# A change to a kernel

A Trainium2 kernel in raw Bass. Each change is traced through the code before it is run; then its result is given, and at the end why.

## The inputs

From the reference program:

~~~python
kernel_name = 'mk_xattn_seq_d2_seqx_r4_2eff22'
~~~

The reference program's inputs, by name, type and shape:

~~~text
x: float32 [64, 256, 256]
ctx_1024: float32 [64, 77, 256]
L0_xattn_trans_W: float32 [512, 256]
L0_xattn_trans_b: float32 [256]
L1_xattn_Wq: float32 [3, 256, 256]
L1_xattn_bq: float32 [3, 256]
L1_xattn_Wk: float32 [3, 256, 256]
L1_xattn_bk: float32 [3, 256]
L1_xattn_Wv: float32 [3, 256, 256]
L1_xattn_bv: float32 [3, 256]
L1_xattn_gamma: float32 [3, 256]
L1_xattn_beta: float32 [3, 256]
L1_xattn_Wff: float32 [3, 256, 256]
L1_xattn_bff: float32 [3, 256]
~~~

## The kernel

This version passes the check below. Parts that the changes do not touch are left out, as marked.

~~~python
from contextlib import ExitStack
import numpy as np
import concourse.bass as bass
from concourse import mybir
ALU = mybir.AluOpType
ACT = mybir.ActivationFunctionType
AX = mybir.AxisListType
F32 = mybir.dt.float32
F32R = mybir.dt.float32r
BF16 = mybir.dt.bfloat16
P = 128
LAYERS = 3
HEADS = 4
EPS = 1e-8
LEAK = 0.2
COL_BQ, COL_BK, COL_GAMMA, COL_BETA, COL_BFF, COL_BT = 0, 1, 2, 3, 4, 5
HEAD_OF_SLOT = [0, 2, 1, 3]
ISSUE_ORDER = [0, 2, 1, 3]
def build_program(nc, x_t, ctx_t, ctx_n, w_align, w_qkvf, columns, bv_row, identity, out_t):
    batches, D, S = x_t.shape
    T_CTX = ctx_n.shape[1]
    DT = D // P
    ST = S // P
    DH = D // HEADS
    ROUNDS = batches // 2
    CTX_PAD = T_CTX + T_CTX % 2
    VH = DH + 1
    assert D == 2 * P and S == 2 * P and DH == 64 and batches % 2 == 0 and T_CTX < P
    CHAINS = range(2)
    with ExitStack() as ctx:
        def sb(name, shape, dt=F32):
            return ctx.enter_context(nc.sbuf_tensor(name, shape, dt))
        def sb2(name, shape, dt=F32):
            return [sb(f"{name}_{c}", shape, dt) for c in "ab"]
        def sem(name):
            return ctx.enter_context(nc.semaphore(name))
        def sem2(name):
            return [sem(f"{name}_{c}") for c in "ab"]
        stage_w = sb("stage_w", [P, 2, 4, D])
        wa_hi = sb("wa_hi", [P, 2 * DT, D], F32R)
        wa_lo = sb("wa_lo", [P, 2 * DT, D], F32R)
# ... lines 42 to 58 left out
        ct_hi = sb2("ct_hi", [P, DT, CTX_PAD], F32R)
        ct_lo = sb2("ct_lo", [P, DT, CTX_PAD], F32R)
        cn = sb2("cn", [P, D])
        c_sum = sb2("c_sum", [P, 1])
# ... lines 63 to 67 left out
        align_pt = sb2("align_pt", [P, S])
        cw = sb2("cw", [P, D])
        th = sb2("th", [P, DT, S])
# ... lines 71 to 77 left out
        keep_k = sb2("keep_k", [P, ST])
        keep_bf = sb2("keep_bf", [P, ST], BF16)
# ... lines 80 to 105 left out
        ps = [ctx.enter_context(nc.psum_tensor(f"ps_{c}", [P, 4, 512], F32)) for c in "ab"]
# ... lines 107 to 109 left out
        w_split = sem("w_split")
        const_rd = sem("const_rd")
        bias_rd = sem("bias_rd")
        pad_rd = sem("pad_rd")
        batch_in = sem2("batch_in")
        out_sent = sem2("out_sent")
        al_sc_mm, al_cw_mm, al_pt_mm, al_x_mm = (sem2(s) for s in ("al_sc_mm", "al_cw_mm", "al_pt_mm", "al_x_mm"))
        nat_mm, q_mm, k_mm, row_mm = (sem2(s) for s in ("nat_mm", "q_mm", "k_mm", "row_mm"))
        va_mm, vb_mm = (sem2(s) for s in ("va_mm", "vb_mm"))
        sc_mm, pt_mm, av_mm, zt_mm, ff_mm = (sem2(s) for s in ("sc_mm", "pt_mm", "av_mm", "zt_mm", "ff_mm"))
        al_e_rd, cw_rd, th_rd = (sem2(s) for s in ("al_e_rd", "cw_rd", "th_rd"))
        nat_rd, q_rd, kraw_rd, p_rd = (sem2(s) for s in ("nat_rd", "q_rd", "kraw_rd", "p_rd"))
        pta_rd, lnt_rd, u_rd = (sem2(s) for s in ("pta_rd", "lnt_rd", "u_rd"))
        x_split, ct_split, csum_rd = (sem2(s) for s in ("x_split", "ct_split", "csum_rd"))
        al_max_rd, al_rs_rd, al_p_rd, al_pt_rd = (sem2(s) for s in ("al_max_rd", "al_rs_rd", "al_p_rd", "al_pt_rd"))
        keepq_rd, keepk_rd, row_rd, none_rd = (sem2(s) for s in ("keepq_rd", "keepk_rd", "row_rd", "none_rd"))
        keepv_rd, vcol_rd, max_rd, ptd_rd = (sem2(s) for s in ("keepv_rd", "vcol_rd", "max_rd", "ptd_rd"))
        rsum_rd, rscale_rd, att_rd, res_rd, bn_rd = (sem2(s) for s in ("rsum_rd", "rscale_rd", "att_rd", "res_rd", "bn_rd"))
        va_rd, vb_rd = (sem2(s) for s in ("va_rd", "vb_rd"))
        mv_rd, var_rd, stde_rd, rstd_rd, z_rd = (sem2(s) for s in ("mv_rd", "var_rd", "stde_rd", "rstd_rd", "z_rd"))
        lnhi_rd, ffl_rd, enc_rd, enchi_rd, final_rd = (sem2(s) for s in ("lnhi_rd", "ffl_rd", "enc_rd", "enchi_rd", "final_rd"))
        lnlo_rd, enclo_rd = (sem2(s) for s in ("lnlo_rd", "enclo_rd"))
        k_rd = [sem2(f"k{m}_rd") for m in range(DT)]
        std_rd = sem2("std_rd")
        def nth(it, l, j=1, per=1):
            return it * (LAYERS * per) + (l * per + j)
        def nth_vb(it, l):
            return it * (LAYERS - 1) + l
        def key_blocks(l):
            return [(0, T_CTX)] if l == 0 else [(s * P, P) for s in range(ST)]
        def bank2(c, b):
            return ps[c][:, b].rearrange("p (m s) -> p m s", m=2)
        BANK_Q, BANK_NATURAL, BANK_ROW = 0, 2, 3
        BANK_K = [[1, 1]] + [[1, 2]] * (LAYERS - 1)
        BANK_VA, BANK_VB, BANK_ZT, BANK_FF = 3, 0, 0, 3
        BANK_OF_TURN = [1, 2, 0, 3]
        BANK_MIX = 1
        BANK_AL_SCORES, BANK_AL_CW = 1, 2
        BANK_AL_X = [2, 0]
        def run_steps(fori, do):
            A, B = 0, 1
            def tail(c, l, it):
                return dict(first=["spread"], keys=["center"], scores_a=["norm", "norm_parts"], values_b=["feed"], turn_a=["leak_a"],
                            turn_b=["leak_b", "encode"]), c, l, it
            def align(c, it):
                return dict(natural=["align_scores"], values_b=["align_turn"],
                            turn_a=["align_out"], turn_b=["align_encode"]), c, 0, it
            def split(c, it):
                return dict(turn_b=["align_split"]), c, 0, it
            def attention(c, l, it, *between):
                head = ["natural", "queries", "keys", "values_a"] if l else ["keys", "natural", "queries", "values_a"]
                def others(name):
                    for places, c2, l2, it2 in between:
                        for other in places.get(name, []):
                            do(other, c2, it2, l2)
                for name in head + ["scores_a", "scores_b", "values_b", "turn_a", "turn_b", "mix"]:
                    do(name, c, it, l)
                    if name == head[0]:
                        others("first")
                    others(name)
            def alone(*groups):
                for places, c, l, it in groups:
                    for names in places.values():
                        for name in names:
                            do(name, c, it, l)
            def chain_round(it_b, it_a, first, last):
                attention(A, 0, it_a, *([] if first else [tail(B, 0, it_b)]))
                if first:
                    alone(tail(A, 0, it_a))
                else:
                    attention(B, 1, it_b, tail(A, 0, it_a))
                attention(A, 1, it_a, *([split(B, it_a)] if first else [tail(B, 1, it_b), split(B, it_a)]))
                if first:
                    alone(tail(A, 1, it_a))
                else:
                    attention(B, 2, it_b, tail(A, 1, it_a))
                coming = [] if last else [split(A, it_a + 1)]
                attention(A, 2, it_a, *([] if first else [tail(B, 2, it_b)]), align(B, it_a), *coming)
                attention(B, 0, it_a, *([tail(A, 2, it_a)] if last else [tail(A, 2, it_a), align(A, it_a + 1)]))
            alone(split(A, 0), align(A, 0))
            chain_round(None, 0, True, False)
            with fori(0, ROUNDS - 2) as it:
                chain_round(it, it + 1, False, False)
            chain_round(ROUNDS - 2, ROUNDS - 1, False, True)
            alone(tail(B, 0, ROUNDS - 1))
            for l in (1, 2):
                attention(B, l, ROUNDS - 1)
                alone(tail(B, l, ROUNDS - 1))
        block = ctx.enter_context(nc.Block())
        W_LOADS = 1 + LAYERS
        @block.sync
        def _(sp):
            def load(c, b):
                sp.dma_start(xt[c][:], x_t[b].rearrange("(k p) s -> p k s", p=P)).then_inc(batch_in[c], 16)
                sp.dma_start(ct[c][:, :, 0:T_CTX], ctx_t[b].rearrange("(k p) s -> p k s", p=P)).then_inc(batch_in[c], 16)
                sp.dma_start(cn[c][0:T_CTX, :], ctx_n[b]).then_inc(batch_in[c], 16)
            sp.dma_start(cols[:], columns).then_inc(const_in, 16)
            sp.dma_start(ident[:], identity).then_inc(const_in, 16)
            sp.dma_start(bv[0:1], bv_row).then_inc(const_in, 16)
            sp.dma_start(bv[32:33], bv_row).then_inc(const_in, 16)
            sp.dma_start(stage_w[:, 0], w_align.rearrange("(k p) n -> p k n", p=P)).then_inc(w_in[0], 16)
            for c in CHAINS:
                load(c, c)
            n = 1
            for l in range(LAYERS):
                for pair in range(2):
                    if n >= 2:
                        sp.wait_ge(w_split, 2 * (n - 1))
                    sp.dma_start(stage_w[:, n % 2].rearrange("p (w k) n -> p w k n", w=2),
                                 w_qkvf[l, 2 * pair:2 * pair + 2].rearrange("w (k p) n -> p w k n", p=P)).then_inc(w_in[n % 2], 16)
                    n += 1
            sp.dma_start(wk0[:], w_qkvf[0, 1].rearrange("(k p) n -> p k n", p=P)).then_inc(wk0_in, 16)
            def next_batch(c, it):
                sp.wait_ge(enc_rd[c], nth(it, 0, DT, DT))
                sp.wait_ge(k_mm[c], nth(it, 0, DT, DT))
                sp.wait_ge(va_mm[c], nth(it, 0))
                load(c, (it + 1) * 2 + c)
            def store(c, it):
                sp.wait_ge(final_rd[c], DT * it + DT)
                sp.dma_start(out_t[it * 2 + c].rearrange("(k p) s -> p k s", p=P), final[c][:]).then_inc(out_sent[c], 16)
            A, B = CHAINS
            next_batch(A, 0)
            store(A, 0)
            next_batch(B, 0)
            with sp.Fori(0, ROUNDS - 2) as it:
                next_batch(A, it + 1)
                store(B, it)
                store(A, it + 1)
                next_batch(B, it + 1)
            store(B, ROUNDS - 2)
            store(A, ROUNDS - 1)
            store(B, ROUNDS - 1)
            for c in CHAINS:
                sp.wait_ge(out_sent[c], 16 * ROUNDS)
        @block.tensor
        def _(pe):
            def three(out, a_hi, a_lo, b_hi, b_lo, first, last):
                pe.matmul(out, a_hi, b_hi, start=first, stop=False)
                pe.matmul(out, a_hi, b_lo, start=False, stop=False)
                return pe.matmul(out, a_lo, b_hi, start=False, stop=last)
            def project(out, l, w, m, hi, lo):
                for k in range(DT):
                    mm = three(out[:, m, :], w_hi[:, l, w, k, m * P:(m + 1) * P], w_lo[:, l, w, k, m * P:(m + 1) * P],
                               hi[:, k, :], lo[:, k, :], k == 0, k == DT - 1)
                return mm
            def align_scores(c, it, l):
                pe.wait_ge(batch_in[c], it * 48 + 48)
                pe.wait_ge(att_rd[c], nth(it, 0, 0, ST))
                for s in range(ST):
                    for k in range(DT):
                        mm = pe.matmul(ps[c][:, BANK_AL_SCORES, s * P:s * P + T_CTX], xt[c][:, k, s * P:(s + 1) * P],
                                       ct[c][:, k, 0:T_CTX], start=k == 0, stop=k == DT - 1)
                mm.then_inc(al_sc_mm[c], 1)
                pe.wait_ge(ct_split[c], 2 * it + 2)
                for k in range(DT):
                    mm = three(ps[c][0:T_CTX, BANK_AL_CW, 0:D], ct_hi[c][:, k, 0:T_CTX], ct_lo[c][:, k, 0:T_CTX],
                               wa_hi[:, DT + k, :], wa_lo[:, DT + k, :], k == 0, k == DT - 1)
                mm.then_inc(al_cw_mm[c], 1)
            def align_turn(c, it, l):
                pe.wait_ge(al_p_rd[c], it + 1)
                for s in range(ST):
                    mm = pe.transpose(ps[c][0:T_CTX, BANK_AL_SCORES, s * P:(s + 1) * P], align_p[c][:, s, :], ident[:])
                mm.then_inc(al_pt_mm[c], 1)
            def align_out(c, it, l):
                pe.wait_ge(x_split[c], 2 * it + 2)
                pe.wait_ge(cw_rd[c], it + 1)
                for m in range(DT):
                    if m == 1:
                        pe.wait_ge(lnt_rd[c], nth(it, 0, 0, DT))
                    for k in range(DT):
                        three(ps[c][:, BANK_AL_X[m], 0:S], wa_hi[:, k, m * P:(m + 1) * P], wa_lo[:, k, m * P:(m + 1) * P],
                              xt_hi[c][:, k, :], xt_lo[c][:, k, :], k == 0, False)
                pe.wait_ge(al_pt_rd[c], it + 1)
                for m in range(DT):
                    pe.matmul(ps[c][:, BANK_AL_X[m], 0:S], cw[c][0:T_CTX, m * P:(m + 1) * P], align_pt[c][0:T_CTX, :],
                              start=False, stop=True).then_inc(al_x_mm[c], 1)
            def natural(c, it, l):
                pe.wait_ge(enc_rd[c], nth(it, l, DT, DT))
                if l == 0:
                    pe.wait_ge(th_rd[c], DT * it + DT)
                else:
                    pe.wait_ge(att_rd[c], nth(it, l, 0, ST))
                for s in range(ST):
                    for m in range(DT):
                        mm = pe.transpose(bank2(c, BANK_NATURAL)[:, s, m * P:(m + 1) * P], enc_t[c][:, m, s * P:(s + 1) * P], ident[:])
                mm.then_inc(nat_mm[c], 1)
            def queries(c, it, l):
                pe.wait_ge(enchi_rd[c], nth(it, l, DT, DT))
                pe.wait_ge(enclo_rd[c], nth(it, l, DT, DT))
                if l > 0:
                    pe.wait_ge(lnt_rd[c], nth(it, l, 0, DT))
                for m in range(DT):
                    mm = project(bank2(c, BANK_Q), l, 0, m, enc_hi[c], enc_lo[c])
                mm.then_inc(q_mm[c], 1)
            def keys(c, it, l):
                def row():
                    pe.wait_ge(u_rd[c], nth(it, l, 0))
                    pe.wait_ge(keepk_rd[c], 2 * nth(it, l))
                    for b, (t, n) in enumerate(key_blocks(l)):
                        mm = pe.matmul(ps[c][:, BANK_ROW, t:t + n], keep_bf[c][0:n, b:b + 1].broadcast_to([n, P]), ident_bf[0:n, 0:n],
                                       start=True, stop=True)
                    mm.then_inc(row_mm[c], 1)
                if l == 0:
                    pe.wait_ge(al_pt_rd[c], it + 1)
                    for m in range(DT):
                        for k in range(DT):
                            mm = pe.matmul(bank2(c, BANK_K[l][m])[:, m, 0:T_CTX], wk0[:, k, m * P:(m + 1) * P], ct[c][:, k, 0:T_CTX],
                                           start=k == 0, stop=k == DT - 1)
                        mm.then_inc(k_mm[c], 1)
                    row()
                else:
                    project(bank2(c, BANK_K[l][0]), l, 1, 0, enc_hi[c], enc_lo[c]).then_inc(k_mm[c], 1)
                    row()
                    pe.wait_ge(nat_rd[c], nth(it, l))
                    project(bank2(c, BANK_K[l][1]), l, 1, 1, enc_hi[c], enc_lo[c]).then_inc(k_mm[c], 1)
            def value_block(c, l, b, bank, half_of_bank):
                t, n = key_blocks(l)[b]
# ... lines 327 to 331 left out
                return pe.matmul(out, ones_r[:, 0:n], bv_split[:, l, :], start=False, stop=True)
            def values_a(c, it, l):
                pe.wait_ge(row_rd[c], nth(it, l))
                value_block(c, l, 0, BANK_VA, 0).then_inc(va_mm[c], 1)
            def values_b(c, it, l):
                if l > 0:
                    pe.wait_ge(p_rd[c], nth(it, l, 2, 2 * HEADS))
                    value_block(c, l, 1, BANK_VB, 0).then_inc(vb_mm[c], 1)
            def scores(c, it, l, s):
                n = T_CTX if l == 0 else S
                for j in ISSUE_ORDER:
                    h = HEAD_OF_SLOT[j]
                    if s == 0 and h % 2 == 0:
                        pe.wait_ge(q_rd[c], nth(it, l, h // 2 + 1, DT))
                        pe.wait_ge(k_rd[h // 2][c], nth(it, l))
                    rows = slice(DH * (h % 2), DH * (h % 2) + DH)
                    mm = pe.matmul(bank2(c, 2 * s + j // 2)[:, j % 2, 0:n], qt[c][rows, h // 2, s * P:(s + 1) * P],
                                   kt[c][rows, h // 2, 0:n], start=True, stop=True)
                    if j % 2 == 1:
                        mm.then_inc(sc_mm[c], 1)
            def scores_a(c, it, l):
                pe.wait_ge(q_rd[c], nth(it, l, DT, DT))
                pe.wait_ge(kraw_rd[c], nth(it, l, 1, DT))
                scores(c, it, l, 0)
            def scores_b(c, it, l):
                pe.wait_ge(nat_rd[c], nth(it, l))
                pe.wait_ge(kraw_rd[c], nth(it, l, DT, DT))
                pe.wait_ge(va_rd[c], nth(it, l))
                scores(c, it, l, 1)
            def turn(c, it, l, slots):
                for j in slots:
# ... lines 363 to 365 left out
                    for b, (t, n) in enumerate(key_blocks(l)):
                        for s in range(ST):
                            mm = pe.transpose(bank2(c, BANK_OF_TURN[j])[0:n, b, s * P:(s + 1) * P], prob[c][:, s, j, t:t + n], ident[:])
                    mm.then_inc(pt_mm[c], 1)
            def turn_a(c, it, l):
                turn(c, it, l, (0, 1))
            def turn_b(c, it, l):
                turn(c, it, l, (2, 3))
            def mix(c, it, l):
                pe.wait_ge(vcol_rd[c], nth(it, l))
                pe.wait_ge(va_rd[c], nth(it, l))
# ... lines 377 to 379 left out
                for s in range(ST):
                    for j in range(HEADS):
# ... lines 382 to 384 left out
                        for b, (t, n) in enumerate(blocks):
                            mm = pe.matmul(ps[c][:, BANK_MIX + s, h * VH:(h + 1) * VH], prob_t[c][0:n, j, b, s * P:(s + 1) * P],
                                           v[c][0:n, b, h, :], start=b == 0, stop=b == len(blocks) - 1)
                    mm.then_inc(av_mm[c], 1)
            def norm(c, it, l):
                for s in range(ST):
                    pe.wait_ge(z_rd[c], nth(it, l, s + 1, ST))
                    for m in range(DT):
                        mm = pe.transpose(bank2(c, BANK_ZT)[:, m, s * P:(s + 1) * P], z[c][:, s, m * P:(m + 1) * P], ident[:])
                mm.then_inc(zt_mm[c], 1)
            def feed(c, it, l):
                pe.wait_ge(lnhi_rd[c], nth(it, l, DT, DT))
                pe.wait_ge(lnlo_rd[c], nth(it, l, DT, DT))
                for m in range(DT):
                    mm = project(bank2(c, BANK_FF), l, 3, m, ln_hi[c], ln_lo[c])
                mm.then_inc(ff_mm[c], 1)
            steps = dict(align_scores=align_scores, align_turn=align_turn, align_out=align_out,
                         natural=natural, queries=queries, keys=keys, values_a=values_a, values_b=values_b, scores_a=scores_a,
                         scores_b=scores_b, turn_a=turn_a, turn_b=turn_b, mix=mix,
                         norm=norm, feed=feed)
            pe.wait_ge(const_in, 64)
            pe.wait_ge(const_rd, 4)
            pe.wait_ge(bias_rd, 3)
            pe.wait_ge(w_split, 2 * (1 + 2 * LAYERS))
            pe.wait_ge(wk0_in, 16)
            run_steps(pe.Fori, lambda name, c, it, l: steps[name](c, it, l) if name in steps else None)
        @block.scalar
        def _(act):
            def col(kind, l, m):
                return cols[:, kind, l, m:m + 1]
            def align_scores(c, it, l):
                act.wait_ge(al_max_rd[c], it + 1)
                for s in range(ST):
                    act.activation(align_e[c][:, s, :], ps[c][:, BANK_AL_SCORES, s * P:s * P + T_CTX], ACT.Exp,
                                   bias=align_nmax[c][:, s:s + 1], accum_out=align_sum[c][:, s:s + 1]).then_inc(al_e_rd[c], 1)
                act.wait_ge(al_cw_mm[c], it + 1)
                act.activation(cw[c][0:T_CTX, :], ps[c][0:T_CTX, BANK_AL_CW, 0:D], ACT.Copy).then_inc(cw_rd[c], 1)
            def enc_high(c, it, l):
                for m in range(DT):
                    act.wait_ge(enc_rd[c], nth(it, l, m + 1, DT))
                    act.activation(enc_hi[c][:, m, :], enc_t[c][:, m, :], ACT.Copy).then_inc(enchi_rd[c], 1)
            def align_out(c, it, l):
                for m in range(DT):
                    act.wait_ge(al_x_mm[c], DT * it + m + 1)
                    act.activation(th[c][:, m, :], ps[c][:, BANK_AL_X[m], 0:S], ACT.Tanh, bias=col(COL_BT, 0, m)).then_inc(th_rd[c], 1)
            def align_encode(c, it, l):
                enc_high(c, it, 0)
            def natural(c, it, l):
                act.wait_ge(nat_mm[c], nth(it, l))
                for s in range(ST):
                    ins = act.activation(enc_n[c][:, s, :], bank2(c, BANK_NATURAL)[:, s, :], ACT.Copy, accum_out=enc_sum[c][:, s:s + 1])
                ins.then_inc(nat_rd[c], 1)
            def queries(c, it, l):
                for m in range(DT):
                    act.wait_ge(q_mm[c], nth(it, l))
                    act.activation(qt[c][:, m, :], bank2(c, BANK_Q)[:, m, :], ACT.Relu, bias=bq_scaled[:, l, m:m + 1],
                                   scale=float(DH) ** -0.5).then_inc(q_rd[c], 1)
            def keys(c, it, l):
                n = T_CTX if l == 0 else S
                act.wait_ge(row_mm[c], nth(it, l))
                for m in range(DT):
                    act.wait_ge(k_rd[m][c], nth(it, l, 0))
                act.activation(keep_row[c][:, 0:n], ps[c][:, BANK_ROW, 0:n], ACT.Copy, accum_out=any_keep[c][:]).then_inc(row_rd[c], 1)
                for m in range(DT):
                    act.wait_ge(k_mm[c], nth(it, l, m + 1 if l else DT, DT))
                    act.activation(kt_raw[c][:, m, 0:n], bank2(c, BANK_K[l][m])[:, m, 0:n], ACT.Relu, bias=col(COL_BK, l, m)
                                   ).then_inc(kraw_rd[c], 1)
            def values_a(c, it, l):
                n = key_blocks(l)[0][1]
                act.wait_ge(keepv_rd[c], nth(it, l))
                act.wait_ge(va_mm[c], nth(it, l))
                act.activation(v[c][0:n, 0, :, 0:DH], bank2(c, BANK_VA)[0:n, 0, :].rearrange("p (h d) -> p h d", h=HEADS), ACT.Relu,
                               scale=keep_v[c][0:n, 0:1]).then_inc(va_rd[c], 1)
# ... lines 458 to 464 left out
            def scores_a(c, it, l):
                exps(c, it, l, 0, (0,))
            def scores_b(c, it, l):
                exps(c, it, l, 0, (1, 2, 3))
            def values_b(c, it, l):
                exps(c, it, l, 1, range(HEADS))
            def turn(c, it, l, j):
                n, nb = (T_CTX, 1) if l == 0 else (P, ST)
                act.wait_ge(pt_mm[c], nth(it, l, j + 1, HEADS))
                act.activation(prob_t[c][0:n, j, 0:nb, :], bank2(c, BANK_OF_TURN[j])[0:n, 0:nb, :], ACT.Copy).then_inc(pta_rd[c], 1)
            def turn_a(c, it, l):
                turn(c, it, l, 0)
            def turn_b(c, it, l):
                turn(c, it, l, 2)
            def norm(c, it, l):
                act.wait_ge(zt_mm[c], nth(it, l))
                for m in range(DT):
                    act.activation(ln_t[c][:, m, :], bank2(c, BANK_ZT)[:, m, :], ACT.Identity, bias=col(COL_BETA, l, m),
                                   scale=col(COL_GAMMA, l, m)).then_inc(lnt_rd[c], 1)
            def encode(c, it, l):
                if l < LAYERS - 1:
                    enc_high(c, it, l + 1)
            def align_split(c, it, l):
                act.wait_ge(batch_in[c], it * 48 + 48)
                act.wait_ge(al_x_mm[c], DT * it)
                act.activation(xt_hi[c][:], xt[c][:], ACT.Copy).then_inc(x_split[c], 1)
            def feed(c, it, l):
                act.wait_ge(ff_mm[c], nth(it, l))
                for m in range(DT):
                    ins = act.activation(ff[c][:, m, :], bank2(c, BANK_FF)[:, m, :], ACT.Identity, bias=col(COL_BFF, l, m))
                ins.then_inc(u_rd[c], 1)
            steps = dict(align_split=align_split, align_scores=align_scores, align_out=align_out, align_encode=align_encode, natural=natural, keys=keys, queries=queries,
                         values_a=values_a, scores_a=scores_a, scores_b=scores_b, values_b=values_b, turn_a=turn_a, turn_b=turn_b, norm=norm, feed=feed, encode=encode)
            act.wait_ge(const_in, 64)
            act.wait_ge(const_rd, 4)
            run_steps(act.Fori, lambda name, c, it, l: steps[name](c, it, l) if name in steps else None)
        @block.gpsimd
        def _(pool):
            def spread(c, it, l):
                pool.wait_ge(var_rd[c], nth(it, l, 2, ST))
                pool.tensor_tensor(std[c][:], var[c][:], half[:], ALU.pow).then_inc(std_rd[c], 1)
            def align_split(c, it, l):
                pool.wait_ge(x_split[c], 2 * it + 1)
                pool.tensor_tensor(xt_lo[c][:], xt[c][:], xt_hi[c][:].bitcast(F32), ALU.subtract).then_inc(x_split[c], 1)
            def keys(c, it, l):
                n = T_CTX if l == 0 else S
                pool.wait_ge(kraw_rd[c], nth(it, l, 2, DT))
                pool.wait_ge(row_rd[c], nth(it, l))
                pool.tensor_tensor(kt[c][:, 1, 0:n], kt_raw[c][:, 1, 0:n], keep_row[c][:, 0:n], ALU.mult).then_inc(k_rd[1][c], 1)
            def enc_low(c, it, l):
                for m in range(DT):
                    pool.wait_ge(enchi_rd[c], nth(it, l, m + 1, DT))
                    pool.tensor_tensor(enc_lo[c][:, m, :], enc_t[c][:, m, :], enc_hi[c][:, m, :].bitcast(F32), ALU.subtract
                                       ).then_inc(enclo_rd[c], 1)
            def encode(c, it, l):
                last = l == LAYERS - 1
                if last:
                    pool.wait_ge(out_sent[c], 16 * it)
                for m in range(DT):
                    pool.wait_ge(ffl_rd[c], nth(it, l, m + 1, DT))
                    pool.tensor_tensor((final if last else enc_t)[c][:, m, :], ff[c][:, m, :], ln_t[c][:, m, :], ALU.add
                                       ).then_inc((final_rd if last else enc_rd)[c], 1)
                if not last:
                    enc_low(c, it, l + 1)
            def align_out(c, it, l):
                for m in range(DT):
                    pool.wait_ge(th_rd[c], DT * it + m + 1)
                    pool.tensor_tensor(enc_t[c][:, m, :], th[c][:, m, :], xt[c][:, m, :], ALU.add).then_inc(enc_rd[c], 1)
            def align_encode(c, it, l):
                enc_low(c, it, 0)
            pool.wait_ge(const_rd, 4)
            steps = dict(keys=keys, spread=spread, encode=encode, align_split=align_split, align_out=align_out, align_encode=align_encode)
            run_steps(pool.Fori, lambda name, c, it, l: steps[name](c, it, l) if name in steps else None)
        @block.vector
        def _(dve):
# ... lines 540 to 546 left out
            dve.tensor_copy(ident_bf[:], ident[:]).then_inc(const_rd, 1)
            dve.tensor_scalar(bq_scaled[:], cols[:, COL_BQ], float(DH) ** -0.5, None, ALU.mult).then_inc(const_rd, 1)
            dve.wait_ge(bias_rd, 1)
            dve.tensor_copy(ones_r[:], ones_f[:]).then_inc(const_rd, 1)
# ... lines 551 to 560 left out
                dve.tensor_copy(hi, stage_w[:, n % 2]).then_inc(w_split, 1)
                dve.wait_ge(w_split, 2 * n + 1)
                dve.tensor_tensor(lo, stage_w[:, n % 2], hi.bitcast(F32), ALU.subtract).then_inc(w_split, 1)
            def align_split(c, it, l):
                dve.wait_ge(batch_in[c], it * 48 + 48)
                dve.wait_ge(pad_rd, 6)
                if not (isinstance(it, int) and it == 0):
                    dve.wait_ge(va_mm[c], nth(it, 0) - LAYERS)
                dve.tensor_copy(ct_hi[c][:, :, 0:T_CTX], ct[c][:, :, 0:T_CTX]).then_inc(ct_split[c], 1)
                dve.tensor_reduce(c_sum[c][0:T_CTX], cn[c][0:T_CTX, :], AX.X, ALU.add).then_inc(csum_rd[c], 1)
                dve.wait_ge(ct_split[c], 2 * it + 1)
                dve.tensor_tensor(ct_lo[c][:, :, 0:T_CTX], ct[c][:, :, 0:T_CTX], ct_hi[c][:, :, 0:T_CTX].bitcast(F32),
                                  ALU.subtract).then_inc(ct_split[c], 1)
            def align_scores(c, it, l):
                dve.wait_ge(csum_rd[c], it + 1)
                for out in (keep_bf, keep_k):
                    dve.tensor_scalar(out[c][0:T_CTX, 0:1], c_sum[c][0:T_CTX], 0.0, None, ALU.not_equal).then_inc(keepk_rd[c], 1)
                dve.wait_ge(al_sc_mm[c], it + 1)
                dve.tensor_reduce(align_nmax[c][:], ps[c][:, BANK_AL_SCORES, 0:S].rearrange("p (s t) -> p s t", s=ST)[:, :, 0:T_CTX], AX.X,
                                  ALU.max, negate=True).then_inc(al_max_rd[c], 1)
                dve.wait_ge(al_e_rd[c], 2 * it + 2)
                dve.reciprocal(align_rsum[c][:], align_sum[c][:]).then_inc(al_rs_rd[c], 1)
                dve.wait_ge(al_rs_rd[c], it + 1)
                dve.tensor_tensor(align_p[c][:], align_e[c][:], align_rsum[c][:].unsqueeze(2).broadcast_to([P, ST, T_CTX]),
                                  ALU.mult).then_inc(al_p_rd[c], 1)
            def align_turn(c, it, l):
                dve.wait_ge(al_pt_mm[c], it + 1)
                dve.tensor_copy(align_pt[c][0:T_CTX, :], ps[c][0:T_CTX, BANK_AL_SCORES, 0:S]).then_inc(al_pt_rd[c], 1)
            def natural(c, it, l):
                dve.wait_ge(nat_rd[c], nth(it, l))
                if l > 0:
                    for out in (keep_bf, keep_k):
                        dve.tensor_scalar(out[c][:], enc_sum[c][:], 0.0, None, ALU.not_equal).then_inc(keepk_rd[c], 1)
                dve.tensor_scalar(keep_q[c][:], enc_sum[c][:], 0.0, None, ALU.not_equal).then_inc(keepq_rd[c], 1)
            def keys(c, it, l):
                n, nb, keys = (T_CTX, 1, T_CTX) if l == 0 else (P, ST, S)
                dve.wait_ge(keepk_rd[c], 2 * nth(it, l))
                dve.wait_ge(row_rd[c], nth(it, l))
                dve.tensor_scalar(none_keep[c][:], any_keep[c][:], 0.0, None, ALU.is_equal).then_inc(none_rd[c], 1)
                dve.wait_ge(kraw_rd[c], nth(it, l, 1, DT))
                dve.tensor_tensor(kt[c][:, 0, 0:keys], kt_raw[c][:, 0, 0:keys], keep_row[c][:, 0:keys], ALU.mult).then_inc(k_rd[0][c], 1)
                dve.wait_ge(none_rd[c], nth(it, l))
                dve.tensor_scalar(keep_v[c][0:n, 0:nb], keep_k[c][0:n, 0:nb], none_keep[c][0:n, 0:1], None,
# ... lines 604 to 607 left out
            def maxes(c, it, l, bank):
                n = T_CTX if l == 0 else S
                dve.wait_ge(sc_mm[c], nth(it, l, bank + 1, 2 * ST))
                dve.tensor_reduce(nmax[c][:, bank // 2, 2 * (bank % 2):2 * (bank % 2) + 2], bank2(c, bank)[:, :, 0:n],
                                  AX.X, ALU.max, negate=True).then_inc(max_rd[c], 1)
            def scores_a(c, it, l):
                maxes(c, it, l, 0)
                maxes(c, it, l, 1)
            def scores_b(c, it, l):
                maxes(c, it, l, 2)
            def values_b(c, it, l):
                maxes(c, it, l, 3)
                if l > 0:
                    dve.wait_ge(vb_mm[c], nth_vb(it, l))
                    dve.tensor_scalar(v[c][:, 1, :, 0:DH], bank2(c, BANK_VB)[:, 0, :].rearrange("p (h d) -> p h d", h=HEADS),
                                      keep_v[c][:, 1:2], 0.0, ALU.mult, ALU.max).then_inc(vb_rd[c], 1)
            def turn(c, it, l, j):
                n, nb = (T_CTX, 1) if l == 0 else (P, ST)
                dve.wait_ge(pt_mm[c], nth(it, l, j + 1, HEADS))
                dve.tensor_copy(prob_t[c][0:n, j, 0:nb, :], bank2(c, BANK_OF_TURN[j])[0:n, 0:nb, :]).then_inc(ptd_rd[c], 1)
            def turn_a(c, it, l):
                turn(c, it, l, 1)
            def turn_b(c, it, l):
                turn(c, it, l, 3)
            def stats(c, it, l, s):
                dve.wait_ge(res_rd[c], nth(it, l, s + 1, ST))
                dve.bn_stats(bn[c][:, s, :], res[c][:, s, :]).then_inc(bn_rd[c], 1)
            def variance(c, it, l, s):
                dve.wait_ge(mv_rd[c], nth(it, l, s + 1, ST))
                dve.tensor_scalar(var[c][:, s:s + 1], mv[c][:, s, 1:2], D / (D - 1.0), None, ALU.mult).then_inc(var_rd[c], 1)
            def mix(c, it, l):
                att_h = att[c][:].rearrange("p s (h d) -> p s h d", h=HEADS)
                def mixed(s):
                    return ps[c][:, BANK_MIX + s, 0:HEADS * VH].rearrange("p (h d) -> p h d", h=HEADS)
                def denominators(s):
                    dve.wait_ge(av_mm[c], nth(it, l, s + 1, ST))
                    dve.reciprocal(rsum[c][:, s], mixed(s)[:, :, DH]).then_inc(rsum_rd[c], 1)
                def factors(s):
                    dve.wait_ge(rsum_rd[c], nth(it, l, s + 1, ST))
                    dve.tensor_scalar(rscale[c][:, s], rsum[c][:, s], keep_q[c][:, s:s + 1], None, ALU.mult).then_inc(rscale_rd[c], 1)
                def attended(s):
                    dve.wait_ge(rscale_rd[c], nth(it, l, s + 1, ST))
                    dve.tensor_tensor(att_h[:, s], mixed(s)[:, :, 0:DH], rscale[c][:, s].unsqueeze(2).broadcast_to([P, HEADS, DH]),
                                      ALU.mult).then_inc(att_rd[c], 1)
                def add_input(s):
                    dve.wait_ge(att_rd[c], nth(it, l, s + 1, ST))
                    dve.tensor_tensor(res[c][:, s, :], att[c][:, s, :], enc_n[c][:, s, :], ALU.add).then_inc(res_rd[c], 1)
# ... lines 655 to 666 left out
            def spread(c, it, l):
                stats(c, it, l, 1)
                dve.wait_ge(bn_rd[c], nth(it, l, 2, ST))
                variance(c, it, l, 0)
                dve.bn_aggr(mv[c][:, 1, :], bn[c][:, 1, :]).then_inc(mv_rd[c], 1)
                variance(c, it, l, 1)
            def center(c, it, l):
                dve.wait_ge(std_rd[c], nth(it, l))
                dve.tensor_scalar(std_eps[c][:], std[c][:], EPS, None, ALU.add).then_inc(stde_rd[c], 1)
                dve.wait_ge(stde_rd[c], nth(it, l))
                dve.reciprocal(rstd[c][:], std_eps[c][:]).then_inc(rstd_rd[c], 1)
                dve.wait_ge(rstd_rd[c], nth(it, l))
                for s in range(ST):
                    dve.tensor_scalar(z[c][:, s, :], res[c][:, s, :], mv[c][:, s, 0:1], rstd[c][:, s:s + 1], ALU.subtract,
                                      ALU.mult).then_inc(z_rd[c], 1)
            def norm_parts(c, it, l):
                for m in range(DT):
                    dve.wait_ge(lnt_rd[c], nth(it, l, m + 1, DT))
                    dve.tensor_copy(ln_hi[c][:, m, :], ln_t[c][:, m, :]).then_inc(lnhi_rd[c], 1)
                    dve.wait_ge(lnhi_rd[c], nth(it, l, m + 1, DT))
                    dve.tensor_tensor(ln_lo[c][:, m, :], ln_t[c][:, m, :], ln_hi[c][:, m, :].bitcast(F32), ALU.subtract
                                      ).then_inc(lnlo_rd[c], 1)
            def leak(c, it, l, m):
                dve.wait_ge(u_rd[c], nth(it, l))
                dve.scalar_tensor_tensor(ff[c][:, m, :], ff[c][:, m, :], LEAK, ff[c][:, m, :], ALU.mult, ALU.max).then_inc(ffl_rd[c], 1)
            def leak_a(c, it, l):
                leak(c, it, l, 0)
            def leak_b(c, it, l):
                leak(c, it, l, 1)
            steps = dict(align_split=align_split, align_scores=align_scores, align_turn=align_turn,
                         natural=natural, keys=keys, spread=spread, values_b=values_b, scores_a=scores_a,
                         scores_b=scores_b, turn_a=turn_a, turn_b=turn_b, mix=mix,
                         center=center, norm_parts=norm_parts, leak_a=leak_a, leak_b=leak_b)
            run_steps(dve.Fori, lambda name, c, it, l: steps[name](c, it, l) if name in steps else None)
def columns_of(vectors):
    n, layers, d = vectors.shape
    return np.ascontiguousarray(vectors.reshape(n, layers, d // P, P).transpose(3, 0, 1, 2))
def kernel(**inputs):
# ... lines 705 to 720 left out
    aps = [nc.dram_tensor(f"in_{n}", x.shape, mybir.dt.from_np(x.dtype), kind="ExternalInput").ap() for n, x in arrays.items()]
    b, s, d = a["x"].shape
    out = nc.dram_tensor("out_t", (b, d, s), F32, kind="ExternalOutput").ap()
# ... lines 724 to 727 left out
~~~

## The check

Each version is built for the chip and then run in the instruction-level simulator with its race detector on. The run must end, and the outputs must be finite and agree with the reference within bounds. A version can fail by a data race, a semaphore race, a deadlock, NaN or inf, wrong values, a read of memory that it has not written, or a refusal by the build. The simulator fills memory that was never written with NaN and refuses most reads of bytes that still belong to an earlier tile.

## Change 1, to the kernel above

~~~diff
--- before.py
+++ after.py
@@ -113,7 +113,7 @@
         pad_rd = sem("pad_rd")
         batch_in = sem2("batch_in")
         out_sent = sem2("out_sent")
-        al_sc_mm, al_cw_mm, al_pt_mm, al_x_mm = (sem2(s) for s in ("al_sc_mm", "al_cw_mm", "al_pt_mm", "al_x_mm"))
+        al_sc_mm, al_pt_mm, al_x_mm = (sem2(s) for s in ("al_sc_mm", "al_pt_mm", "al_x_mm"))
         nat_mm, q_mm, k_mm, row_mm = (sem2(s) for s in ("nat_mm", "q_mm", "k_mm", "row_mm"))
         va_mm, vb_mm = (sem2(s) for s in ("va_mm", "vb_mm"))
         sc_mm, pt_mm, av_mm, zt_mm, ff_mm = (sem2(s) for s in ("sc_mm", "pt_mm", "av_mm", "zt_mm", "ff_mm"))
@@ -133,6 +133,10 @@
         std_rd = sem2("std_rd")
         def nth(it, l, j=1, per=1):
             return it * (LAYERS * per) + (l * per + j)
+        def first_batch(it):
+            return isinstance(it, int) and it == 0
+        def last_batch(it):
+            return isinstance(it, int) and it == ROUNDS - 1
         def nth_vb(it, l):
             return it * (LAYERS - 1) + l
         def key_blocks(l):
@@ -144,27 +148,33 @@
         BANK_VA, BANK_VB, BANK_ZT, BANK_FF = 3, 0, 0, 3
         BANK_OF_TURN = [1, 2, 0, 3]
         BANK_MIX = 1
-        BANK_AL_SCORES, BANK_AL_CW = 1, 2
+        BANK_AL_SCORES = 1
         BANK_AL_X = [2, 0]
+        AL_CW = slice(D, 2 * D)
         def run_steps(fori, do):
             A, B = 0, 1
             def tail(c, l, it):
-                return dict(first=["spread"], keys=["center"], scores_a=["norm", "norm_parts"], values_b=["feed"], turn_a=["leak_a"],
-                            turn_b=["leak_b", "encode"]), c, l, it
-            def align(c, it):
-                return dict(natural=["align_scores"], values_b=["align_turn"],
-                            turn_a=["align_out"], turn_b=["align_encode"]), c, 0, it
+                late = dict(turn_b=["leak_b", "encode"]) if l < LAYERS - 1 else dict(turn_b=["leak_b"], mix=["encode"])
+                return dict(first=["spread"], keys=["center"], scores_a=["norm", "norm_parts"], values_b=["feed"],
+                            turn_a=["leak_a"], **late), c, l, it
             def split(c, it):
                 return dict(turn_b=["align_split"]), c, 0, it
+            def align_a(it):
+                return dict(queries=["align_scores"], values_a=["align_probs"], scores_b=["align_turn", "align_x"],
+                            values_b=["align_out"], turn_b=["align_encode"]), A, 0, it
+            def align_b_attention(it):
+                return dict(values_a=["align_split"], scores_b=["align_scores"], values_b=["align_probs"],
+                            turn_a=["align_turn"]), B, 0, it
+            def align_b_output(it):
+                return dict(scores_b=["align_x"], values_b=["align_out"], turn_b=["align_encode"]), B, 0, it
             def attention(c, l, it, *between):
-                head = ["natural", "queries", "keys", "values_a"] if l else ["keys", "natural", "queries", "values_a"]
                 def others(name):
                     for places, c2, l2, it2 in between:
                         for other in places.get(name, []):
                             do(other, c2, it2, l2)
-                for name in head + ["scores_a", "scores_b", "values_b", "turn_a", "turn_b", "mix"]:
+                for name in ["natural", "queries", "keys", "values_a", "scores_a", "scores_b", "values_b", "turn_a", "turn_b", "mix"]:
                     do(name, c, it, l)
-                    if name == head[0]:
+                    if name == "natural":
                         others("first")
                     others(name)
             def alone(*groups):
@@ -173,20 +183,20 @@
                         for name in names:
                             do(name, c, it, l)
             def chain_round(it_b, it_a, first, last):
-                attention(A, 0, it_a, *([] if first else [tail(B, 0, it_b)]))
+                attention(A, 0, it_a, *([] if first else [tail(B, 0, it_b)]), align_b_attention(it_a))
                 if first:
                     alone(tail(A, 0, it_a))
                 else:
                     attention(B, 1, it_b, tail(A, 0, it_a))
-                attention(A, 1, it_a, *([split(B, it_a)] if first else [tail(B, 1, it_b), split(B, it_a)]))
+                attention(A, 1, it_a, *([] if first else [tail(B, 1, it_b)]))
                 if first:
                     alone(tail(A, 1, it_a))
                 else:
                     attention(B, 2, it_b, tail(A, 1, it_a))
-                coming = [] if last else [split(A, it_a + 1)]
-                attention(A, 2, it_a, *([] if first else [tail(B, 2, it_b)]), align(B, it_a), *coming)
-                attention(B, 0, it_a, *([tail(A, 2, it_a)] if last else [tail(A, 2, it_a), align(A, it_a + 1)]))
-            alone(split(A, 0), align(A, 0))
+                attention(A, 2, it_a, *([] if first else [tail(B, 2, it_b)]), align_b_output(it_a),
+                          *([] if last else [split(A, it_a + 1)]))
+                attention(B, 0, it_a, tail(A, 2, it_a), *([] if last else [align_a(it_a + 1)]))
+            alone(split(A, 0), align_a(0))
             chain_round(None, 0, True, False)
             with fori(0, ROUNDS - 2) as it:
                 chain_round(it, it + 1, False, False)
@@ -229,13 +239,13 @@
                 sp.dma_start(out_t[it * 2 + c].rearrange("(k p) s -> p k s", p=P), final[c][:]).then_inc(out_sent[c], 16)
             A, B = CHAINS
             next_batch(A, 0)
+            next_batch(B, 0)
             store(A, 0)
-            next_batch(B, 0)
             with sp.Fori(0, ROUNDS - 2) as it:
                 next_batch(A, it + 1)
                 store(B, it)
+                next_batch(B, it + 1)
                 store(A, it + 1)
-                next_batch(B, it + 1)
             store(B, ROUNDS - 2)
             store(A, ROUNDS - 1)
             store(B, ROUNDS - 1)
@@ -254,34 +264,35 @@
                 return mm
             def align_scores(c, it, l):
                 pe.wait_ge(batch_in[c], it * 48 + 48)
-                pe.wait_ge(att_rd[c], nth(it, 0, 0, ST))
+                pe.wait_ge(ct_split[c], 2 * it + 2)
+                pe.wait_ge(att_rd[c], nth(it, 0, 0, ST) - (0 if c == 0 or first_batch(it) else ST * (LAYERS - 1)))
+                for k in range(DT):
+                    three(ps[c][0:T_CTX, BANK_AL_SCORES, AL_CW], ct_hi[c][:, k, 0:T_CTX], ct_lo[c][:, k, 0:T_CTX],
+                          wa_hi[:, DT + k, :], wa_lo[:, DT + k, :], k == 0, k == DT - 1)
                 for s in range(ST):
                     for k in range(DT):
                         mm = pe.matmul(ps[c][:, BANK_AL_SCORES, s * P:s * P + T_CTX], xt[c][:, k, s * P:(s + 1) * P],
                                        ct[c][:, k, 0:T_CTX], start=k == 0, stop=k == DT - 1)
                 mm.then_inc(al_sc_mm[c], 1)
-                pe.wait_ge(ct_split[c], 2 * it + 2)
-                for k in range(DT):
-                    mm = three(ps[c][0:T_CTX, BANK_AL_CW, 0:D], ct_hi[c][:, k, 0:T_CTX], ct_lo[c][:, k, 0:T_CTX],
-                               wa_hi[:, DT + k, :], wa_lo[:, DT + k, :], k == 0, k == DT - 1)
-                mm.then_inc(al_cw_mm[c], 1)
             def align_turn(c, it, l):
                 pe.wait_ge(al_p_rd[c], it + 1)
+                pe.wait_ge(cw_rd[c], it + 1)
                 for s in range(ST):
                     mm = pe.transpose(ps[c][0:T_CTX, BANK_AL_SCORES, s * P:(s + 1) * P], align_p[c][:, s, :], ident[:])
                 mm.then_inc(al_pt_mm[c], 1)
-            def align_out(c, it, l):
+            def align_x(c, it, l):
                 pe.wait_ge(x_split[c], 2 * it + 2)
-                pe.wait_ge(cw_rd[c], it + 1)
+                pe.wait_ge(att_rd[c], nth(it, 0, 0, ST))
                 for m in range(DT):
                     if m == 1:
                         pe.wait_ge(lnt_rd[c], nth(it, 0, 0, DT))
                     for k in range(DT):
-                        three(ps[c][:, BANK_AL_X[m], 0:S], wa_hi[:, k, m * P:(m + 1) * P], wa_lo[:, k, m * P:(m + 1) * P],
+                        three(bank2(c, BANK_AL_X[m])[:, m, :], wa_hi[:, k, m * P:(m + 1) * P], wa_lo[:, k, m * P:(m + 1) * P],
                               xt_hi[c][:, k, :], xt_lo[c][:, k, :], k == 0, False)
+            def align_out(c, it, l):
                 pe.wait_ge(al_pt_rd[c], it + 1)
                 for m in range(DT):
-                    pe.matmul(ps[c][:, BANK_AL_X[m], 0:S], cw[c][0:T_CTX, m * P:(m + 1) * P], align_pt[c][0:T_CTX, :],
+                    pe.matmul(bank2(c, BANK_AL_X[m])[:, m, :], cw[c][0:T_CTX, m * P:(m + 1) * P], align_pt[c][0:T_CTX, :],
                               start=False, stop=True).then_inc(al_x_mm[c], 1)
             def natural(c, it, l):
                 pe.wait_ge(enc_rd[c], nth(it, l, DT, DT))
@@ -296,8 +307,7 @@
             def queries(c, it, l):
                 pe.wait_ge(enchi_rd[c], nth(it, l, DT, DT))
                 pe.wait_ge(enclo_rd[c], nth(it, l, DT, DT))
-                if l > 0:
-                    pe.wait_ge(lnt_rd[c], nth(it, l, 0, DT))
+                pe.wait_ge(lnt_rd[c], nth(it, l, 0, DT))
                 for m in range(DT):
                     mm = project(bank2(c, BANK_Q), l, 0, m, enc_hi[c], enc_lo[c])
                 mm.then_inc(q_mm[c], 1)
@@ -309,8 +319,11 @@
                         mm = pe.matmul(ps[c][:, BANK_ROW, t:t + n], keep_bf[c][0:n, b:b + 1].broadcast_to([n, P]), ident_bf[0:n, 0:n],
                                        start=True, stop=True)
                     mm.then_inc(row_mm[c], 1)
+                if c == 0 and l == 0:
+                    pe.wait_ge(al_pt_rd[c], it + 1)
+                if c == 1 and l == 1 and not last_batch(it):
+                    pe.wait_ge(al_pt_rd[c], it + 2)
                 if l == 0:
-                    pe.wait_ge(al_pt_rd[c], it + 1)
                     for m in range(DT):
                         for k in range(DT):
                             mm = pe.matmul(bank2(c, BANK_K[l][m])[:, m, 0:T_CTX], wk0[:, k, m * P:(m + 1) * P], ct[c][:, k, 0:T_CTX],
@@ -351,7 +364,7 @@
                         mm.then_inc(sc_mm[c], 1)
             def scores_a(c, it, l):
                 pe.wait_ge(q_rd[c], nth(it, l, DT, DT))
-                pe.wait_ge(kraw_rd[c], nth(it, l, 1, DT))
+                pe.wait_ge(kraw_rd[c], nth(it, l, 1 if l else DT, DT))
                 scores(c, it, l, 0)
             def scores_b(c, it, l):
                 pe.wait_ge(nat_rd[c], nth(it, l))
@@ -398,7 +411,7 @@
                 for m in range(DT):
                     mm = project(bank2(c, BANK_FF), l, 3, m, ln_hi[c], ln_lo[c])
                 mm.then_inc(ff_mm[c], 1)
-            steps = dict(align_scores=align_scores, align_turn=align_turn, align_out=align_out,
+            steps = dict(align_scores=align_scores, align_turn=align_turn, align_x=align_x, align_out=align_out,
                          natural=natural, queries=queries, keys=keys, values_a=values_a, values_b=values_b, scores_a=scores_a,
                          scores_b=scores_b, turn_a=turn_a, turn_b=turn_b, mix=mix,
                          norm=norm, feed=feed)
@@ -412,13 +425,12 @@
         def _(act):
             def col(kind, l, m):
                 return cols[:, kind, l, m:m + 1]
-            def align_scores(c, it, l):
+            def align_probs(c, it, l):
                 act.wait_ge(al_max_rd[c], it + 1)
                 for s in range(ST):
                     act.activation(align_e[c][:, s, :], ps[c][:, BANK_AL_SCORES, s * P:s * P + T_CTX], ACT.Exp,
                                    bias=align_nmax[c][:, s:s + 1], accum_out=align_sum[c][:, s:s + 1]).then_inc(al_e_rd[c], 1)
-                act.wait_ge(al_cw_mm[c], it + 1)
-                act.activation(cw[c][0:T_CTX, :], ps[c][0:T_CTX, BANK_AL_CW, 0:D], ACT.Copy).then_inc(cw_rd[c], 1)
+                act.activation(cw[c][0:T_CTX, :], ps[c][0:T_CTX, BANK_AL_SCORES, AL_CW], ACT.Copy).then_inc(cw_rd[c], 1)
             def enc_high(c, it, l):
                 for m in range(DT):
                     act.wait_ge(enc_rd[c], nth(it, l, m + 1, DT))
@@ -426,7 +438,7 @@
             def align_out(c, it, l):
                 for m in range(DT):
                     act.wait_ge(al_x_mm[c], DT * it + m + 1)
-                    act.activation(th[c][:, m, :], ps[c][:, BANK_AL_X[m], 0:S], ACT.Tanh, bias=col(COL_BT, 0, m)).then_inc(th_rd[c], 1)
+                    act.activation(th[c][:, m, :], bank2(c, BANK_AL_X[m])[:, m, :], ACT.Tanh, bias=col(COL_BT, 0, m)).then_inc(th_rd[c], 1)
             def align_encode(c, it, l):
                 enc_high(c, it, 0)
             def natural(c, it, l):
@@ -493,7 +505,7 @@
                 for m in range(DT):
                     ins = act.activation(ff[c][:, m, :], bank2(c, BANK_FF)[:, m, :], ACT.Identity, bias=col(COL_BFF, l, m))
                 ins.then_inc(u_rd[c], 1)
-            steps = dict(align_split=align_split, align_scores=align_scores, align_out=align_out, align_encode=align_encode, natural=natural, keys=keys, queries=queries,
+            steps = dict(align_split=align_split, align_probs=align_probs, align_out=align_out, align_encode=align_encode, natural=natural, keys=keys, queries=queries,
                          values_a=values_a, scores_a=scores_a, scores_b=scores_b, values_b=values_b, turn_a=turn_a, turn_b=turn_b, norm=norm, feed=feed, encode=encode)
             act.wait_ge(const_in, 64)
             act.wait_ge(const_rd, 4)
@@ -564,17 +576,14 @@
             def align_split(c, it, l):
                 dve.wait_ge(batch_in[c], it * 48 + 48)
                 dve.wait_ge(pad_rd, 6)
-                if not (isinstance(it, int) and it == 0):
+                if not first_batch(it):
                     dve.wait_ge(va_mm[c], nth(it, 0) - LAYERS)
                 dve.tensor_copy(ct_hi[c][:, :, 0:T_CTX], ct[c][:, :, 0:T_CTX]).then_inc(ct_split[c], 1)
                 dve.tensor_reduce(c_sum[c][0:T_CTX], cn[c][0:T_CTX, :], AX.X, ALU.add).then_inc(csum_rd[c], 1)
                 dve.wait_ge(ct_split[c], 2 * it + 1)
                 dve.tensor_tensor(ct_lo[c][:, :, 0:T_CTX], ct[c][:, :, 0:T_CTX], ct_hi[c][:, :, 0:T_CTX].bitcast(F32),
                                   ALU.subtract).then_inc(ct_split[c], 1)
-            def align_scores(c, it, l):
-                dve.wait_ge(csum_rd[c], it + 1)
-                for out in (keep_bf, keep_k):
-                    dve.tensor_scalar(out[c][0:T_CTX, 0:1], c_sum[c][0:T_CTX], 0.0, None, ALU.not_equal).then_inc(keepk_rd[c], 1)
+            def align_probs(c, it, l):
                 dve.wait_ge(al_sc_mm[c], it + 1)
                 dve.tensor_reduce(align_nmax[c][:], ps[c][:, BANK_AL_SCORES, 0:S].rearrange("p (s t) -> p s t", s=ST)[:, :, 0:T_CTX], AX.X,
                                   ALU.max, negate=True).then_inc(al_max_rd[c], 1)
@@ -583,6 +592,10 @@
                 dve.wait_ge(al_rs_rd[c], it + 1)
                 dve.tensor_tensor(align_p[c][:], align_e[c][:], align_rsum[c][:].unsqueeze(2).broadcast_to([P, ST, T_CTX]),
                                   ALU.mult).then_inc(al_p_rd[c], 1)
+            def align_out(c, it, l):
+                dve.wait_ge(csum_rd[c], it + 1)
+                for out in (keep_bf, keep_k):
+                    dve.tensor_scalar(out[c][0:T_CTX, 0:1], c_sum[c][0:T_CTX], 0.0, None, ALU.not_equal).then_inc(keepk_rd[c], 1)
             def align_turn(c, it, l):
                 dve.wait_ge(al_pt_mm[c], it + 1)
                 dve.tensor_copy(align_pt[c][0:T_CTX, :], ps[c][0:T_CTX, BANK_AL_SCORES, 0:S]).then_inc(al_pt_rd[c], 1)
@@ -693,7 +706,7 @@
                 leak(c, it, l, 0)
             def leak_b(c, it, l):
                 leak(c, it, l, 1)
-            steps = dict(align_split=align_split, align_scores=align_scores, align_turn=align_turn,
+            steps = dict(align_split=align_split, align_probs=align_probs, align_turn=align_turn, align_out=align_out,
                          natural=natural, keys=keys, spread=spread, values_b=values_b, scores_a=scores_a,
                          scores_b=scores_b, turn_a=turn_a, turn_b=turn_b, mix=mix,
                          center=center, norm_parts=norm_parts, leak_a=leak_a, leak_b=leak_b)
~~~

### Trace

1. Hunks in order.
- `al_cw_mm` removed.
- `first_batch`, `last_batch` added.
- `BANK_AL_CW` removed; `AL_CW` is columns 256:512 of bank 1. The last layer's `encode` moves to `mix`. `align` splits into `align_a`, `align_b_attention`, `align_b_output`. Layer 0 runs natural, queries, keys.
- `chain_round`: B's split, scores, probs and turn move into `attention(A, 0)`.
- Sync: `next_batch(B)` moves before `store(A)`.
- PE `align_scores`: cw group into bank 1, new `att_rd` count. `align_turn` waits `cw_rd`. `align_x` is split off; outputs are `bank2(...)[:, m, :]` of banks 2 and 0.
- PE `queries` always waits `lnt_rd`. `keys` gets new `al_pt_rd` waits. `scores_a` waits both `kraw_rd` counts at layer 0.
- ACT `align_probs` loses the `al_cw_mm` wait and reads `AL_CW`.
- DVE keep writes move to `align_out`; step tables updated.

The mask tail of DVE `keys`, `exps`, `mix`, `turn` and `value_block` are partly left out and are not guessed at.

2. Schedule. DT = ST = 2. Round r runs: att(A,0,r) with tail(B,0,r-1) and B-align-attention(r); att(B,1,r-1); att(A,1,r); att(B,2,r-1); att(A,2,r) with tail(B,2,r-1), B-output(r), split(A,r+1); att(B,0,r) with tail(A,2,r), align_a(r+1). B's batch r is therefore split and scored between its layer 0 and layer 1 of batch r-1.

3. Does the earlier load deadlock? `next_batch(B, r-1)` needs `enc_rd`, `k_mm` and `va_mm` of att(B,0,r-1), the end of round r-1. On SP the order is next(A,0), next(B,0), store(A,0), next(A,1), store(B,0), next(B,1), store(A,1). `store(B,0)` needs B's last `encode`, at `mix` of att(A,2,1). `next_batch(B,1)` needs att(B,0,1), which is later. Pool `encode(A,2,1)` needs `out_sent` ≥ 16 from store(A,0), already issued. The B load for round 2 comes before att(A,0,2) needs it. No cycle forms.

4. Does the load or the split overwrite live B buffers? `xt[B]` readers: the splits, PE `align_scores`, Pool `align_out`. All precede `enc_rd[B]` ≥ 6it+2. `ct` is last read by the key matmuls, covered by `k_mm`. `cn` is read by the `c_sum` reduce, which DVE `align_out` waits on (`csum_rd`), and PE `row` waits `keepk_rd` before `values_a`. DVE `align_split` waits `va_mm` ≥ 3r-2, layer 0 of batch r-1, the last `ct_hi` user; that also follows the keep writes reading `c_sum`. ACT waits `al_x_mm` ≥ 2r before `xt_hi`. Pool's `xt_lo` follows through `x_split`.

5. Bank 1 of B at `align_scores(B,r)`. The last user is `mix(B,0,r-1)`. The count is 6r-4: r=1 gives 2, r=2 gives 8, which are the second `attended` of layer 0 in batch r-1. For r=0 it is 0. With a loop variable, `first_batch` is False and the subtraction is a constant. For A the count 6(r+1) is the end of att(A,2,r). Both match.

6. Two groups in one bank. The cw group finishes with `stop` before the score groups start. The Trainium skill, "PSUM — Partial Sum Buffer", states that a first matmul clears the written-bits but not the data. The cw bytes at 256:512 stay readable, and nothing accumulates on them afterwards. Each score group's k=1 follows its own k=0 directly.

7. Removed `al_cw_mm` wait. ACT waits `al_max_rd`, which follows `al_sc_mm`, carried by the last matmul. The same page states that matmuls complete in program order, so cw is complete. Is bank 1 shared between engines? The DVE reduce precedes ACT through `al_max_rd`. Within `align_probs`, the cw copy can overlap only DVE's SBUF work. The transposes wait `al_p_rd` and `cw_rd`. `cw[B]` is overwritten only after PE `align_out(B,r-1)`, which precedes `align_scores(B,r)` on PE.

8. Next writer of B's bank 1. In att(B,1,r-1), `natural` uses bank 2, `queries` bank 0, and `keys` bank 1 after `al_pt_rd` ≥ it+2 = r+1. That is the DVE copy of batch r. The final att(B,1,ROUNDS-1) skips it correctly. In the last round `it_b` = ROUNDS-2 waits ROUNDS, which is reached. For round 0, `keys(B,0,0)` follows PE `align_out`, which waited `al_pt_rd` ≥ 1. In later rounds `keys(B,0,r)` follows `align_x`, which waited `att_rd` ≥ 6r. Meanwhile tail(B,0,r-1) uses banks 0 and 3 only.

9. `align_x` and `align_out`. Bank 2 waits `att_rd` ≥ 6r, bank 0 waits `lnt_rd` ≥ 6r; `norm` sits at `scores_a`, before `scores_b`, for both chains. Between `align_x` and `align_out` the same chain runs only `feed`, in bank 3, so the open groups keep their bits. ACT reads the same `[:, m, :]` views. `cw` is ordered by `cw_rd`, waited earlier on PE. `natural` at layer 0 waits `th_rd` ≥ 2r+2, freeing bank 2 and also bank 0 for `queries`.

10. `enc_t` hazard. Pool `align_out` writes `enc_t` at `values_b`; the last-layer `encode` writes `final`. Readers of `enc_t` in layer 2 (PE `natural`, ACT `enc_high`, Pool `enc_low`) precede `queries` on PE, and so precede `al_x_mm` and `th_rd`. The moved `encode` reads `ff` and `ln_t`; the next `norm` follows PE `keys` and later steps. Its PE chain waits `enclo_rd`, which now comes before that `encode` on Pool. Does anything order the read before the next `ln_t` write? Pool `keys(c,0)` follows `encode` on Pool's queue, and `scores` waits `k_rd[1]`. The completion of a later Pool instruction on the same partitions stands for the earlier read, since each core takes its instructions in order. Pool `spread` adds `std_rd` on the same path. This closes, relying on same-engine order.

11. Keep writes moved to DVE `align_out`. `keepk_rd` gains two per layer in unchanged order: layer 0 writes come after layers 1 and 2 of the previous batch, for B in att(A,2,r). PE `row` of layer 2 read `keep_bf` before `row_rd`, which DVE `keys` waited. `keep_k` was read by DVE `keys` of layer 2, many waits earlier.

12. New layer-0 order. `natural`, then `queries` (bank 0), `keys` (bank 1, row in bank 3 after `u_rd`). PE `keys(A,0)` waits `al_pt_rd` ≥ it+1. `scores_a` writes banks 0 and 1; both key halves are in bank 1, and the wait is now for the second `kraw_rd`. `first` still fires after `natural`.

13. Engine order against waits. In att(A,0,r), B split sits at `values_a`, scores at `scores_b`, probs at `values_b`, turn at `turn_a`. Each waits only on earlier steps or on its own step. In `align_probs`, DVE max, ACT exps, DVE reciprocal form no cycle. For A, `align_scores` at `queries` waits `att_rd` from the previous `mix` and `ct_split` from the previous `turn_b`. `align_encode` follows `align_out`. `enc_rd` still counts two per layer in order.

14. Semaphore counts with several incrementers. `batch_in[B]` is waited at the full 48(r+1), and the next load is issued only after consumption. `x_split` alternates ACT then Pool, with ACT's next increment behind `al_x_mm`. No wait can be met by two different increments.

15. Weighing. No printed line shows a certain fault. The riskiest new accesses are the write of B's bank 1 between layers, closed by the `att_rd` count 6r-4 and by `pe.wait_ge(al_pt_rd[c], it + 2)`, and the delayed last `encode`, closed through Pool order and `k_rd[1]`. The forecast is a pass, with a data race as the remaining risk.

Verdict before the run: it passes the check (chance of passing: 72 in 100).

### Result

The version passed the check.

## Why change 1 passed

A near version failed with a data race:

~~~text
PsumBankConflict: PSUM bank conflict (core 0): PE WRITE(ps_a) and the earlier Activation READ(ps_a) both use PSUM bank 1, partitions 0-31, and nothing orders them: the earlier instruction is Activation instruction #15 and engine PE is only synchronized with Activation instructions through #14.
Prior Instruction I-2786 : ACT Activation wait:S[k_mm_a]>=2 out=[dt.float32@kt_raw_a_set+256:[[512, 128], [1, 77]]] in=[dt.float32@ps_a_set+768:[[2048, 128], [1, 77]], dt.float32@cols_set+7:[[36, 128], [1, 1]], 1, 0] func=ActivationFunctionType.Relu  update:S[kraw_rd_a]++1
[cut]
~~~

From that version to this one:

~~~diff
--- before.py
+++ after.py
@@ -365,5 +365,5 @@
             def scores_a(c, it, l):
                 pe.wait_ge(q_rd[c], nth(it, l, DT, DT))
-                pe.wait_ge(kraw_rd[c], nth(it, l, 1, DT))
+                pe.wait_ge(kraw_rd[c], nth(it, l, 1 if l else DT, DT))
                 scores(c, it, l, 0)
             def scores_b(c, it, l):
~~~

The tightest place is bank 1 at layer 0. `BANK_K = [[1, 1]] + [[1, 2]] * (LAYERS - 1)` puts both key halves of layer 0 in bank 1, and ACT reads them in two Relu activations, each raising `kraw_rd` by one. `scores(c, it, l, 0)` writes `bank2(c, 2 * s + j // 2)`, banks 0 and 1. The line that holds is `pe.wait_ge(kraw_rd[c], nth(it, l, 1 if l else DT, DT))`: for batch 0 it waits for 2, not 1.

The kernel before the change waited for one count only. There layer 0 ran `keys` before `queries`, so ACT's key reads stood ahead of the activations that raise `q_rd`, and the `q_rd` wait covered them. The new order puts them behind.

The near version keeps the old count. Its message names I-2786, a Relu writing `kt_raw_a` at +256 and reading `ps_a` at +768 = 512 + 256: bank 1, second half. PE is synchronized through Activation #14, and this read is #15. The PE write is cut from the message; it is likely the slot-2 score matmul, issued before the `k_rd[h // 2]` wait for the second half.

The rule is in the message and in the Trainium skill, "PSUM — Partial Sum Buffer": two engines on one bank and quadrant must be ordered, whatever the columns.

The trace in hindsight. The forecast was right. Step 12 decided it: both key halves in bank 1, the second `kraw_rd` awaited. Step 15 did not rank that access among the riskiest.

Step 10 holds in every round: only the last layer's `encode` moved, the next `ln_t` write lies in layer 0 of the next batch behind Pool `keys` and `k_rd[1]`, and after a chain's last batch there is none. Its one doubt is the reliance on Pool's own order. Step 3 is wrong on one detail: the `enc_rd` count that `next_batch(B, r-1)` waits for is raised by Pool `align_out` in att(A,2,r-1), not in att(B,0,r-1). Step 12 is wrong in "still": before the change `first` fired after `keys` at layer 0. Neither slip alters the forecast.

Step 4's "the last `ct_hi` user" rests on left-out `value_block` lines; step 11's `keep_k` read is partly left out. The pass settles the step 10 doubt in the simulator only; the chip is not run.

To carry over. When steps of a raw Bass schedule are reordered, recheck each PSUM bank write whose protection came from a wait on a later instruction in the reader engine's queue. Count every read of that bank, both halves included, against the count the writer waits for.
